# A change to a kernel

A Trainium2 kernel in Tile for eight cores. Each change is traced through the code before it is run; then its result is given, and at the end why.

## The inputs

From the reference program:

~~~python
kernel_name = 'mk_conv_preact_d2_conv_nchw32_a29c12'
~~~

The reference program's inputs, by name, type and shape, before any split over the cores:

~~~text
x: bfloat16 [16, 32, 256, 256]
L0_conv_w_c1: bfloat16 [8, 32]
L0_conv_w_c2: bfloat16 [128, 8]
L0_conv_weight1: bfloat16 [4, 32, 32, 3, 3]
L0_conv_weight2: bfloat16 [4, 32, 32, 3, 3]
L0_conv_weight3: bfloat16 [4, 32, 32, 3, 3]
L1_conv_weight: bfloat16 [32, 32, 64, 64]
L1_conv_bias: bfloat16 [32, 1, 1]
~~~

## The kernel

This version passes the check below.

~~~python
import numpy as np
from concourse import mybir, bass
from concourse.bass import RemoteDMATransfer, Dst
from concourse.libnrt import PhysicalAddress, get_dma_mask_from_physical, logical_to_physical_core_id
from concourse.kernels.custom_comms.mesh import tile_mesh_alltoall_device
BF = mybir.dt.bfloat16
F32 = mybir.dt.float32
ALU = mybir.AluOpType
ACTF = mybir.ActivationFunctionType
AX = mybir.AxisListType
GROUPS = [list(range(8))]
WP = 260
NI = 2
def input_shard_spec():
    return {"x": (("core_a", "core_b", "hbm"), None, None, None)}
def _tables():
    t = {}
    cm = np.arange(128) % 32
    p2 = np.arange(128) % 32
    t["a1"] = np.concatenate(
        [(p2[:, None] // 2 == cm[None, :] // 2) / 8.0, (p2[:, None] == cm[None, :]) / 4.0], 1)
    t["id128"] = np.eye(128)
    t["i4"] = (p2[:, None] == np.arange(32)[None, :]) * 1.0
    t["m4"] = (np.arange(128)[:, None] // 32 == np.arange(4)[None, :]) * 1.0
    k = np.arange(64)
    kh = (k // 8) * 8 + (k % 2) * 4 + (k % 8) // 2 + 96
    kw = np.arange(64) + 96
    h = np.arange(256)
    ah = 2 * np.pi * ((h[:, None] * kh[None, :]) % 256) / 256
    bw = 2 * np.pi * ((h[:, None] * kw[None, :]) % 256) / 256
    f1 = np.concatenate([np.cos(ah), np.sin(ah)], 1)
    t["f1"] = f1.reshape(128, 2, 128).reshape(128, 256)
    f2c = np.concatenate([np.cos(bw), np.sin(bw)], 1)
    f2s = np.concatenate([-np.sin(bw), np.cos(bw)], 1)
    f2 = np.stack([f2c, f2s], 1).reshape(2, 128, 2, 128)
    t["f2"] = f2.transpose(1, 0, 2, 3).reshape(128, 512)
    cb = np.stack([np.cos(bw) + np.sin(bw), np.cos(bw) - np.sin(bw)], 0)
    t["cb"] = cb.transpose(2, 0, 1).reshape(64, 512)
    g = np.stack([np.cos(ah), np.sin(ah)], 0).reshape(2, 128, 2, 64)
    t["gm"] = g.transpose(0, 3, 2, 1).reshape(128, 256)
    return {n: np.ascontiguousarray(a, dtype=np.float32) for n, a in t.items()}
def kernel(tc, ins, outs):
    nc = tc.nc
    x, out = ins["x"], outs[0]
    w5 = ins["L1_conv_weight"]
    V, S, G, T = nc.vector, nc.scalar, nc.gpsimd, nc.tensor
    pid = nc.sync.partition_id()
    with tc.tile_pool(name="dram", bufs=1, space=bass.MemoryType.DRAM) as dp, \
         tc.tile_pool(name="sb", bufs=1) as sp, \
         tc.tile_pool(name="psc", bufs=3, space=bass.MemoryType.PSUM) as psc, \
         tc.tile_pool(name="psl", bufs=2, space=bass.MemoryType.PSUM) as psl:
        def conv_ps():
            return psc.tile([128, 4, 256], F32, name="cps", tag="cps")
        def l1_ps():
            return psl.tile([128, 512], F32, name="lps", tag="lps")
        raws = {}
        def load_chunk(i, q, engines):
            h = q // 2
            if q % 2 == 0:
                raws[i, h] = sp.tile([128, 32, WP], BF, name="raw", tag="big", bufs=4)
            t = raws[i, h]
            v = x[i].rearrange("c (m g) w -> g c m w", g=4)
            o = (q % 2) * 16
            for g in range(4):
                engines[g % len(engines)].dma_start(
                    out=t[32 * g:32 * g + 32, o:o + 16, 2:258], in_=v[g, :, q * 16:q * 16 + 16, :])
        for q in range(4):
            load_chunk(0, q, [nc.sync])
        dum = sp.tile([128, 2], F32, name="dum")
        V.memset(dum[:], 1.0)
        S.activation(dum[:, 1:2], dum[:, 0:1], ACTF.Sqrt)
        tab = {n: nc.inline_tensor(a, name="tab_" + n) for n, a in _tables().items()}
        def const(n, dt, shape):
            t = sp.tile(shape, dt, name="c_" + n)
            G.dma_start(t[:], tab[n][:])
            return t
        a1 = const("a1", F32, [128, 256])
        wc1b = sp.tile([32, 8], BF, name="wc1b")
        G.dma_start(out=wc1b[:], in_=ins["L0_conv_w_c1"].rearrange("k c -> c k"))
        wc2b = sp.tile([8, 4, 32], BF, name="wc2b")
        wc2v = ins["L0_conv_w_c2"].rearrange("(o e) k -> k e o", e=4)
        for e in range(4):
            G.dma_start(out=wc2b[:, e, :], in_=wc2v[:, e, :])
        m4 = const("m4", F32, [128, 4])
        i4 = const("i4", BF, [128, 32])
        wnat = []
        for ci, nm in enumerate(("L0_conv_weight1", "L0_conv_weight2", "L0_conv_weight3")):
            t = sp.tile([128, 288], BF, name=f"wnat{ci}")
            nc.sync.dma_start(out=t[:], in_=ins[nm].rearrange("e o c a b -> (e o) (c a b)"))
            wnat.append(t)
        biasb = sp.tile([128, 1], BF, name="biasb")
        for g in range(4):
            nc.sync.dma_start(out=biasb[32 * g:32 * g + 32, :], in_=ins["L1_conv_bias"].rearrange("o a b -> o (a b)"))
        Z = sp.tile([128, 260], BF, name="Z")
        V.memset(Z[:], 0.0)
        def ring(n, r):
            t = sp.tile([128, r, WP], BF, name=n)
            if n != "xB":
                G.memset(t[:, :, 0:2], 0.0)
                G.memset(t[:, :, 258:260], 0.0)
            return t
        xB, g1, d1, g2, d2 = ring("xB", 8), ring("g1", 12), ring("d1", 12), ring("g2", 8), ring("d2", 12)
        Wc = [sp.tile([128, 3, 3, 2, 32], BF, name=f"Wc{i}") for i in range(NI)]
        for i in range(NI):
            G.memset(Wc[i][:], 0.0)
        f1 = const("f1", BF, [128, 256])
        f2 = const("f2", BF, [128, 512])
        id128 = const("id128", BF, [128, 128])
        cb = const("cb", BF, [64, 512])
        gm = const("gm", BF, [128, 256])
        ND, NA = 20, 4
        bnst = [sp.tile([128, 32, 6], F32, name=f"bnst{i}") for i in range(NI)]
        acc = [sp.tile([128, 2, 4], F32, name=f"acc{i}") for i in range(NI)]
        def stats_dve(i, q, k):
            t, o = raws[i, q // 2], (q % 2) * 16
            V.bn_stats(bnst[i][:, q * 5 + k, :], t[:, o + 2 * k:o + 2 * k + 2, 2:258])
        def stats_act(i, q):
            t, o = raws[i, q // 2], (q % 2) * 16
            src = t[:, o + 10:o + 16, 2:258]
            j1 = sp.tile([128, 6, 256], BF, name="junk", tag="recv1")
            S.activation(j1[:], src, ACTF.Copy, accum_out=acc[i][:, 0, q:q + 1])
            S.activation(j1[:], src, ACTF.Square, accum_out=acc[i][:, 1, q:q + 1])
        gns, cbias = [], []
        def rsqrt(a):
            V.tensor_scalar(a, a, 1e-5, None, ALU.add)
            S.activation(a, a, ACTF.Sqrt)
            S.activation(dum[:, 1:2], dum[:, 0:1], ACTF.Exp)
            V.reciprocal(a, a)
        def weights(i):
            mv = sp.tile([128, 2], F32, name=f"mv{i}")
            V.bn_aggr(mv[:], bnst[i][:, 0:ND, :])
            s2 = sp.tile([128, 2], F32, name=f"s2_{i}")
            sa = sp.tile([128, 2], F32, name=f"sa_{i}")
            V.reduce_sum(sa[:], acc[i][:], axis=AX.X)
            V.tensor_tensor(s2[:, 1:2], mv[:, 0:1], mv[:, 0:1], ALU.mult)
            V.tensor_tensor(s2[:, 1:2], s2[:, 1:2], mv[:, 1:2], ALU.add)
            V.tensor_copy(s2[:, 0:1], mv[:, 0:1])
            V.tensor_scalar(s2[:], s2[:], 40.0 / 64.0, None, ALU.mult)
            V.scalar_tensor_tensor(s2[:], sa[:], 1.0 / 16384.0, s2[:], ALU.mult, ALU.add)
            ps = l1_ps()
            T.matmul(ps[:, 0:2], a1[:, 0:128], s2[:], start=True, stop=True)
            T.matmul(ps[:, 2:3], a1[:, 128:256], s2[:, 0:1], start=True, stop=True)
            yield
            gs = sp.tile([128, 3], F32, name=f"gs{i}")
            V.tensor_copy(gs[:], ps[:, 0:3])
            gn = sp.tile([128, 2], F32, name=f"gn{i}")
            gap = sp.tile([128, 1], F32, name=f"gap{i}")
            V.tensor_copy(gn[:, 0:1], gs[:, 0:1])
            V.tensor_tensor(gn[:, 1:2], gs[:, 0:1], gs[:, 0:1], ALU.mult)
            V.tensor_tensor(gn[:, 1:2], gs[:, 1:2], gn[:, 1:2], ALU.subtract)
            rsqrt(gn[:, 1:2])
            V.tensor_scalar(gap[:], gs[:, 2:3], gn[:, 0:1], gn[:, 1:2], ALU.subtract, ALU.mult)
            gns.append(gn)
            ps2 = l1_ps()
            T.matmul(ps2[0:8, 0:1], wc1[:], gap[0:32, :], start=True, stop=True)
            yield
            hT = sp.tile([8, 1], F32, name=f"hT{i}")
            V.tensor_scalar(hT[:], ps2[0:8, 0:1], 0.0, None, ALU.max)
            ps3 = l1_ps()
            for g in range(4):
                for e in range(4):
                    T.matmul(ps3[32 * g:32 * g + 32, e:e + 1], wc2[:, e], hT[:], start=True, stop=True)
            yield
            mx = sp.tile([128, 1], F32, name=f"mx{i}")
            V.reduce_max(mx[:], ps3[:, 0:4], axis=AX.X)
            lg = sp.tile([128, 4], F32, name=f"lg{i}")
            V.tensor_scalar(lg[:], ps3[:, 0:4], mx[:], None, ALU.subtract)
            ex = sp.tile([128, 4], F32, name=f"ex{i}")
            sm = sp.tile([128, 1], F32, name=f"sm{i}")
            S.activation(ex[:], lg[:], ACTF.Exp, scale=1.0 / 30.0)
            for h in range(2):
                zv = Z[:, 0:64].rearrange("p (j w) -> p j w", w=2)
                V.tensor_scalar(raws[i, h][:, :, 0:2], zv, gn[:, 0:1], None, ALU.add)
                V.tensor_scalar(raws[i, h][:, :, 258:260], zv, gn[:, 0:1], None, ALU.add)
            V.reduce_sum(sm[:], ex[:], axis=AX.X)
            V.reciprocal(sm[:], sm[:])
            V.tensor_tensor(ex[:], ex[:], m4[:], ALU.mult)
            cf = sp.tile([128, 1], F32, name=f"cf{i}")
            V.reduce_sum(cf[:], ex[:], axis=AX.X)
            V.tensor_tensor(cf[:], cf[:], sm[:], ALU.mult)
            D = sp.tile([128, 32], BF, name=f"D{i}")
            V.tensor_scalar(D[:], i4[:], cf[:], None, ALU.mult)
            mb = sp.tile([128, 2], BF, name=f"mb{i}")
            V.tensor_copy(mb[:, 0:1], gn[:, 0:1])
            V.tensor_tensor(mb[:, 1:2], gn[:, 0:1], mb[:, 0:1], ALU.subtract)
            yield
            pw = conv_ps()
            for ci in range(3):
                wv = wnat[ci][:].rearrange("p (c k) -> p c k", k=9)
                for r in range(2):
                    for ky in range(3):
                        g = ky + r
                        for kx in range(3):
                            o = (kx * 2 + r) * 32
                            T.matmul(pw[32 * g:32 * g + 32, ci, o:o + 32], wv[:, :, ky * 3 + kx], D[:],
                                     start=True, stop=True)
            pv = pw[:, 0:3, 0:192].rearrange("p i (k r o) -> p i k r o", k=3, r=2)
            for pr, r in ((slice(0, 96), 0), (slice(32, 64), 1), (slice(64, 128), 1)):
                V.tensor_scalar(Wc[i][pr, 0, :, r, :], pv[pr, 0, :, r, :], gn[pr, 1:2], None, ALU.mult)
            for ci in (1, 2):
                for pr, r in ((slice(0, 96), 0), (slice(32, 64), 1), (slice(64, 128), 1)):
                    S.copy(Wc[i][pr, ci, :, r, :], pv[pr, ci, :, r, :])
            yield
            pb = l1_ps()
            for half in range(2):
                for dx in range(3):
                    T.matmul(pb[64 * half:64 * half + 64, 0:2], Wc[i][:, 0, dx].rearrange("p r o -> p (r o)"), mb[:],
                             start=(dx == 0), stop=(dx == 2))
            yield
            cbi = sp.tile([128, 1], F32, name=f"cbi{i}")
            V.reduce_sum(cbi[:], pb[:, 0:2], axis=AX.X)
            V.tensor_scalar(cbi[:], cbi[:], -1.0, None, ALU.mult)
            cbias.append(cbi)
        def first_stats():
            for q in range(4):
                for k in range(5):
                    stats_dve(0, q, k)
                stats_act(0, q)
        bias = sp.tile([128, 1], F32, name="bias")
        V.tensor_copy(bias[:], biasb[:])
        wc1 = sp.tile([32, 8], F32, name="wc1")
        V.tensor_copy(wc1[:], wc1b[:])
        wc2 = sp.tile([8, 4, 32], F32, name="wc2")
        V.tensor_copy(wc2[:], wc2b[:])
        nbias = sp.tile([128, 1], F32, name="nbias")
        V.tensor_scalar(nbias[:], bias[:], -1.0, None, ALU.mult)
        W2 = sp.tile([128, 4, 64, 64], BF, name="W2")
        G.memset(W2[:], 0.0)
        def build_w2(hf):
            wn = sp.tile([128, 2, 32, 64], BF, name="wn", tag="av")
            for s2 in range(2):
                for s in (2 * hf, 2 * hf + 1):
                    nc.sync.dma_start(out=wn[32 * s2:32 * s2 + 32, s % 2],
                                      in_=w5[:, :, bass.ds(pid * 8 + (4 * s2 + s), 1), :].rearrange("c o x y -> c o (x y)"))
                    if s2 or s:
                        row = 64 - pid * 8 - (4 * s2 + s)
                    else:
                        row = ((8 - pid) % 8) * 8
                    nc.sync.dma_start(out=wn[64 + 32 * s2:96 + 32 * s2, s % 2],
                                      in_=w5[:, :, bass.ds(row, 1), :].rearrange("c o x y -> c o (x y)"))
            for s2 in range(2):
                for s in (2 * hf, 2 * hf + 1):
                    G.tensor_copy(W2[32 * s2:32 * s2 + 32, s, :, 32 * s2:32 * s2 + 32],
                                  wn[32 * s2:32 * s2 + 32, s % 2].rearrange("c o y -> c y o"))
                    pr = slice(64 + 32 * s2, 96 + 32 * s2)
                    sv = wn[pr, s % 2].rearrange("c o y -> c y o")
                    G.tensor_copy(W2[pr, s, 0:1, 32 * s2:32 * s2 + 32], sv[:, 0:1, :])
                    G.tensor_copy(W2[pr, s, 1:64, 32 * s2:32 * s2 + 32], sv[:, 63:0:-1, :])
        def segs(j0, j1, *mods):
            j = j0
            while j < j1:
                n = min([j1 - j] + [m - (j + off) % m for off, m in mods])
                yield j, n
                j += n
        def load_res(i, v):
            xr = sp.tile([128, 8, 256], BF, name="xr", tag="xr", bufs=3)
            vr = x[i][:, 1:253, :].rearrange("c (m g) w -> g c m w", g=4)
            lo, hi = max(8 * v, 1), min(8 * v + 8, 64)
            if hi > lo:
                for g in range(4):
                    nc.sync.dma_start(out=xr[32 * g:32 * g + 32, lo - 8 * v:hi - 8 * v, :],
                                      in_=vr[g, :, lo - 1:hi - 1, :])
            if v == 0:
                nc.sync.dma_start(out=xr[96:128, 0, :], in_=x[i, :, 0, :])
            if v == 8:
                for g in range(3):
                    nc.sync.dma_start(out=xr[32 * g:32 * g + 32, 0, :], in_=x[i, :, 253 + g, :])
            return xr
        def make_xb(i, u):
            lo, hi = max(4 * u, 1), min(4 * u + 4, 65)
            for j, n in segs(lo, hi, (-1, 32)):
                S.copy(xB[0:64, j % 8:j % 8 + n, :], raws[i, (j - 1) // 32][64:128, (j - 1) % 32:(j - 1) % 32 + n, :])
            lo, hi = 4 * u, min(4 * u + 4, 64)
            if hi > lo:
                V.tensor_copy(xB[64:128, lo % 8:lo % 8 + hi - lo, :], raws[i, lo // 32][0:64, lo % 32:lo % 32 + hi - lo, :])
            mean = gns[i][:, 0:1]
            if u == 0:
                V.tensor_scalar(xB[0:64, 0, :], Z[0:64, :], mean[0:64], None, ALU.add)
            if u == 16:
                V.tensor_scalar(xB[64:128, 0, :], Z[64:128, :], mean[64:128], None, ALU.add)
        def mms(i, ci, u, A, B, bmax):
            ps = conv_ps()
            for b in range(2):
                j0 = 4 * u + 2 * b
                if j0 > 64:
                    break
                hi = min(j0 + 2, 65)
                ha, hb = A(max(j0, 1), hi), B(j0, min(hi, bmax + 1))
                for k in range(max(len(ha), len(hb))):
                    for dx in range(3):
                        w = Wc[i][:, ci, dx].rearrange("p r o -> p (r o)")
                        for half, hs in ((0, ha), (1, hb)):
                            if k < len(hs):
                                j, n, t, o = hs[k]
                                T.matmul(ps[64 * half:64 * half + 64, j - 4 * u:j - 4 * u + n, :], w,
                                         t[:, o:o + n, 1 + dx:257 + dx], start=(dx == 0), stop=(dx == 2))
            return ps
        def src_ring(t, r):
            return lambda a, b: [(j, n, t, j % r) for j, n in segs(a, b, (0, r))]
        def src_raw(i):
            return lambda a, b: [(j, n, raws[i, (j - 1) // 32], (j - 1) % 32) for j, n in segs(a, b, (-1, 32))]
        def conv1(i, u):
            ps = mms(i, 0, u, src_raw(i), src_ring(xB, 8), 64)
            cbi = cbias[i]
            def ev(pr, j, n):
                S.activation(g1[pr, j % 12:j % 12 + n, 2:258], ps[pr, j - 4 * u:j - 4 * u + n, :], ACTF.Identity,
                             bias=cbi[pr, :])
            if u == 0:
                ev(slice(0, 128), 1, 3)
                ev(slice(96, 128), 0, 1)
                V.memset(g1[64:96, 0, 2:258], 0.0)
            elif u < 16:
                ev(slice(0, 128), 4 * u, 4)
            else:
                ev(slice(0, 96), 64, 1)
                V.memset(g1[96:128, 64 % 12, 2:258], 0.0)
            if u < 16:
                o = 4 * u % 12
                V.tensor_copy(d1[0:64, o:o + 4, :], g1[64:128, o:o + 4, :])
            for j, n in segs(max(4 * u, 1), min(4 * u + 4, 65), (0, 12), (-1, 12)):
                V.tensor_copy(d1[64:128, (j - 1) % 12:(j - 1) % 12 + n, :], g1[0:64, j % 12:j % 12 + n, :])
        def conv2(i, u):
            ps = mms(i, 1, u, src_ring(g1, 12), src_ring(d1, 12), 63)
            if u == 0:
                S.copy(g2[:, 1:4, 2:258], ps[:, 1:4, :])
                S.copy(g2[64:128, 0, 2:258], ps[64:128, 0, :])
                V.memset(g2[0:64, 0, 2:258], 0.0)
            elif u < 16:
                o = 4 * u % 8
                S.copy(g2[:, o:o + 4, 2:258], ps[:])
            else:
                S.copy(g2[0:64, 0, 2:258], ps[0:64, 0, :])
                V.memset(g2[64:128, 0, 2:258], 0.0)
            for j, n in segs(max(4 * u, 1), min(4 * u + 4, 65), (0, 8), (0, 12)):
                V.tensor_copy(d2[64:128, j % 12:j % 12 + n, :], g2[0:64, j % 8:j % 8 + n, :])
            if u < 16:
                for j, n in segs(4 * u, 4 * u + 4, (0, 8), (1, 12)):
                    V.tensor_copy(d2[0:64, (j + 1) % 12:(j + 1) % 12 + n, :], g2[64:128, j % 8:j % 8 + n, :])
        x1d = [dp.tile([32, 65, 4, 256], BF, name=f"x1d{i}", addr_space="Local") for i in range(NI)]
        st2 = [sp.tile([128, 2, 18], F32, name=f"st2_{i}") for i in range(NI)]
        for i in range(NI):
            G.memset(st2[i][:], 0.0)
        def conv3(i, u, xr):
            ps = mms(i, 2, u, src_ring(d2, 12), src_ring(g2, 8), 64)
            dv = x1d[i][:].rearrange("c j g w -> g c j w")
            o = 4 * (u % 2)
            def add(pr, s, col):
                t = xr[pr, s.start + o:s.stop + o, :]
                V.scalar_tensor_tensor(t, ps[pr, s, :], bias[pr, :], t, ALU.add, ALU.add,
                                       accum_out=st2[i][pr, 0, col:col + 1])
                jk = sp.tile([128, 4, 256], BF, name="jk", tag="jk")
                S.activation(jk[pr, s, :], t, ACTF.Square, bias=nbias[pr, :], accum_out=st2[i][pr, 1, col:col + 1])
            if u == 0:
                add(slice(0, 128), slice(1, 4), 0)
                add(slice(96, 128), slice(0, 1), 17)
            elif u < 16:
                add(slice(0, 128), slice(0, 4), u)
            else:
                add(slice(0, 96), slice(0, 1), 16)
            if u == 1:
                for g in range(4):
                    nc.sync.dma_start(out=dv[g, :, 1:8, :], in_=xr[32 * g:32 * g + 32, 1:8, :])
                nc.sync.dma_start(out=dv[3, :, 0, :], in_=xr[96:128, 0, :])
            elif u == 16:
                for g in range(3):
                    nc.sync.dma_start(out=dv[g, :, 64, :], in_=xr[32 * g:32 * g + 32, 0, :])
            elif u % 2 == 1:
                v = u // 2
                for g in range(4):
                    nc.sync.dma_start(out=dv[g, :, 8 * v:8 * v + 8, :], in_=xr[32 * g:32 * g + 32, :, :])
        x1T = {}
        def load_x1t(i, hc, e):
            if e == 0:
                x1T[i, hc] = sp.tile([128, 16, 2, 256], BF, name="x1T", tag="big", bufs=4)
            src = x1d[i][:].rearrange("c j g w -> c (j g) w")[:, 3:259, :].rearrange("c (p t) w -> p c t w", t=2)
            nc.sync.dma_start(out=x1T[i, hc][16 * e:16 * e + 16], in_=src[16 * e:16 * e + 16, 16 * hc:16 * hc + 16])
        xrs = {}
        def conv_all(hook, piece):
            for t in range(17 + 17 + 3):
                for i in range(NI):
                    s = t - 17 * i
                    if not 0 <= s < 20:
                        continue
                    if s == 0:
                        make_xb(i, 0)
                    if s < 17:
                        conv1(i, s)
                        if s + 1 < 17:
                            make_xb(i, s + 1)
                        piece()
                    if 0 <= s - 2 < 17:
                        conv2(i, s - 2)
                        piece()
                    if 0 <= s - 3 < 17:
                        conv3(i, s - 3, xrs[i, (s - 3) // 2])
                        piece()
                    if s % 2 == 1 and s // 2 <= 8:
                        xrs[i, s // 2] = load_res(i, s // 2)
                    done = (s - 4) // 2 if s < 19 else 8
                    was = (s - 5) // 2
                    for hc, first in ((0, 12), (1, 17)):
                        if s >= first:
                            for e in range(0 if s == first else was, done):
                                load_x1t(i, hc, e)
                hook(t)
        r2s = {}
        def gn2(i):
            s2 = sp.tile([128, 2], F32, name=f"s22_{i}")
            V.reduce_sum(s2[:], st2[i][:], axis=AX.X)
            V.tensor_scalar(s2[:], s2[:], 1.0 / 16384.0, None, ALU.mult)
            V.tensor_tensor(s2[:, 0:1], s2[:, 0:1], bias[:], ALU.subtract)
            ps = l1_ps()
            T.matmul(ps[:, 0:2], a1[:, 0:128], s2[:], start=True, stop=True)
            yield
            gs = sp.tile([128, 2], F32, name=f"gs2{i}")
            V.tensor_copy(gs[:], ps[:, 0:2])
            r2 = sp.tile([128, 1], F32, name=f"r2{i}")
            V.tensor_tensor(r2[:], gs[:, 0:1], gs[:, 0:1], ALU.mult)
            V.tensor_tensor(r2[:], gs[:, 1:2], r2[:], ALU.subtract)
            rsqrt(r2[:])
            V.tensor_scalar(r2[:], r2[:], 1.0 / 65536.0, None, ALU.mult)
            r2s[i] = r2
        AT, spec, recv1, mixed, recv2, Tp, Vt = ({} for _ in range(7))
        def st1(i, c0):
            if c0 == 0:
                AT[i] = sp.tile([128, 2, 128, 32], BF, name="AT", tag="av")
            xt = x1T[i, c0 // 16]
            ps = l1_ps()
            pv = ps[:].rearrange("p (a c k) -> p a c k", a=2, c=2)
            for wt in range(2):
                for c in range(2):
                    for t in range(2):
                        T.matmul(pv[:, wt, c, :], xt[:, c0 % 16 + c, t, wt * 128:wt * 128 + 128],
                                 f1[:, t * 128:t * 128 + 128], start=(t == 0), stop=(t == 1))
            o = AT[i][:, :, :, c0:c0 + 2]
            iv = pv.rearrange("p a c k -> p a k c")
            if c0 % 4 == 0:
                S.copy(o, iv)
            else:
                V.tensor_copy(o, iv)
        f2v = f2[:].rearrange("p (a b f) -> p a b f", a=2, b=2)
        def st2p(i, q0):
            if q0 == 0:
                spec[i] = sp.tile([128, 8, 256], BF, name="spec", tag="spec")
            ps = l1_ps()
            for q in range(8):
                for e in range(2):
                    n = 0
                    for wt in range(2):
                        for cs in range(2):
                            k0 = cs * 64 + 2 * (q0 + q)
                            T.matmul(ps[64 * e:64 * e + 64, q * 64:q * 64 + 64],
                                     AT[i][:, wt, k0:k0 + 2, :].rearrange("p s c -> p (s c)"),
                                     f2v[:, wt, cs, 64 * e:64 * e + 64], start=(n == 0), stop=(n == 3))
                            n += 1
            o = spec[i][:, q0 // 4:q0 // 4 + 2, :].rearrange("p a f -> p (a f)")
            S.activation(o, ps[:], ACTF.Copy, scale=r2s[i][:])
        def a2a1(i):
            recv1[i] = sp.tile([128, 8, 256], BF, name="recv1", tag="recv1")
            tile_mesh_alltoall_device(tc, recv1[i][:], spec[i][:], replica_groups=GROUPS)
        def mix(i, spl):
            if spl == 0:
                mixed[i] = sp.tile([128, 8, 128], BF, name="mixed", tag="mixed")
            ps = l1_ps()
            pv = ps[:].rearrange("p (k b) -> p k b", k=64)
            for sph in range(2):
                s = spl * 2 + sph
                for kw in range(64):
                    T.matmul(pv[64 * sph:64 * sph + 64, kw, :], W2[:, s, kw, :],
                             recv1[i][:, :, s * 64 + kw], start=True, stop=True)
            V.tensor_copy(mixed[i][:, :, spl * 64:spl * 64 + 64].rearrange("p r f -> p f r"), pv)
        def a2a2(i):
            recv2[i] = sp.tile([128, 8, 128], BF, name="recv2", tag="recv2")
            tile_mesh_alltoall_device(tc, recv2[i][:], mixed[i][:], replica_groups=GROUPS)
        def tpose(i, r0):
            if r0 == 0:
                Tp[i] = sp.tile([64, 64, 32], BF, name="Tp", tag="spec")
            ps = l1_ps()
            for r in range(2):
                for spl in range(2):
                    n = (r * 2 + spl) * 128
                    T.matmul(ps[0:64, n:n + 128], recv2[i][:, r0 + r, spl * 64:spl * 64 + 64], id128[:],
                             start=True, stop=True)
            S.copy(Tp[i][:, r0 * 8:r0 * 8 + 16, :].rearrange("p k o -> p (k o)"), ps[0:64, :])
        def inv_a(i, o0):
            if o0 == 0:
                Vt[i] = sp.tile([128, 32, 256], BF, name="Vt", tag="av")
            ps = l1_ps()
            for o in range(2):
                for v in range(2):
                    T.matmul(ps[64 * v:64 * v + 64, o * 256:o * 256 + 256], Tp[i][:, :, o0 + o],
                             cb[:, v * 256:v * 256 + 256], start=True, stop=True)
            S.copy(Vt[i][:, o0:o0 + 2, :].rearrange("p o w -> p (o w)"), ps[:])
        def inv_b(i, o0, t):
            xt = x1T[i, o0 // 16]
            ps = l1_ps()
            T.matmul(ps[:], gm[:, t * 128:t * 128 + 128],
                     Vt[i][:, o0:o0 + 2, :].rearrange("p o w -> p (o w)"), start=True, stop=True)
            xv = xt[:, o0 % 16:o0 % 16 + 2, t, :]
            V.tensor_tensor(xv, ps[:].rearrange("p (o w) -> p o w", o=2), xv, ALU.add)
        NS = 4
        rbuf = sp.tile([128, NS, 7, 512], BF, name="rbuf")
        oall = out.rearrange("(r i) c (p t) w -> i c p r (t w)", i=NI, t=2)
        oown = out.rearrange("(r i) c (p t) w -> r i p c (t w)", i=NI, t=2)
        def gather(i, c_lo, c_hi):
            def xch(c):
                return x1T[i, c // 16][:, c % 16].rearrange("p t w -> p (t w)")
            with tc.collective(replica_groups=GROUPS, shared_outs=[rbuf[:]], sems=2 * NS, alternate_barrier_sems=True) as cc:
                for arm in tc.SwitchCoreId([mybir.EngineType.Pool], n=128):
                    r = arm.logical % 8
                    phys = [logical_to_physical_core_id(arm.logical - r + s, arm.node_id_4) for s in range(8)]
                    pas = [PhysicalAddress.from_phys(p, node_id=arm.node_id_4) for p in phys]
                    if r == 0:
                        masks = [get_dma_mask_from_physical(arm.pa.phys, p) for p in phys]
                        tot = sum(bin(get_dma_mask_from_physical(p, arm.pa.phys)).count("1") for p in phys[1:])
                        free = 0xffff
                        eng = {}
                        for s in sorted(range(1, 8), key=lambda s: bin(masks[s]).count("1")):
                            e = masks[s] & free
                            eng[s] = e & -e
                            free &= ~eng[s]
                        cc.wait_entry_barrier(synchronizes=[rbuf[:]])
                        def credit(c):
                            k = c % NS
                            sem = cc.sems[NS + k]
                            cc.remote_sem_update(sem, pid=pas[1].pnc, routing_id=pas[1].rid, dma_engine_mask=eng[1],
                                                 release=[rbuf[:, k]])
                            cc.remote_dma_fused([RemoteDMATransfer(
                                dma_engine_mask=eng[s],
                                dst=Dst(rid=pas[s].rid, pnc=pas[s].pnc, write_sem=sem.sem)) for s in range(2, 8)])
                        for c in range(c_lo, c_hi):
                            k = c % NS
                            if c % 4 == 0:
                                nc.gpsimd.dma_start(out=oown[0, i][:, c:c + 4, :],
                                                    in_=x1T[i, c // 16][:, c % 16:c % 16 + 4].rearrange("p c t w -> p c (t w)"))
                            cc.wait_inc(cc.sems[k], tot, acquire=[rbuf[:, k]])
                            nc.gpsimd.dma_start(out=oall[i, c][:, 1:8, :], in_=rbuf[:, k])
                            if c - 1 >= c_lo and c - 1 + NS < c_hi:
                                credit(c - 1)
                    else:
                        mask = get_dma_mask_from_physical(arm.pa.phys, phys[0])
                        for c in range(c_lo, c_hi):
                            k = c % NS
                            if c - NS >= c_lo:
                                cc.wait_inc(cc.sems[NS + k], 1, block_collective=True)
                            cc.remote_dma(rbuf[:, k, r - 1, :], xch(c), remote_sem=cc.sems[k],
                                          pid=pas[0].pnc, routing_id=pas[0].rid, dma_engine_mask=mask)
        def schedule():
            first_stats()
            for _ in weights(0):
                pass
            slots = [[] for _ in range(111)]
            def put(k, f):
                slots[k].append(f)
            w1 = weights(1)
            for n in range(7):
                put(34 + 2 * n, lambda: next(w1, None))
            g2n = gn2(0)
            at = 63
            put(at - 2, lambda: next(g2n, None))
            put(at, lambda: next(g2n, None))
            for n in range(16):
                put(at + n // 4, lambda n=n: st1(0, 2 * n))
            at += 4
            for n in range(4):
                put(at + n // 2, lambda n=n: st2p(0, 8 * n))
            at += 2
            put(at, lambda: a2a1(0))
            at += 4
            for n in range(2):
                put(at + n, lambda n=n: mix(0, n))
            put(at + 1, lambda: a2a2(0))
            at += 6
            for n in range(4):
                put(at + n // 2, lambda n=n: tpose(0, 2 * n))
            at += 2
            for n in range(17):
                if n < 16:
                    put(at + n // 2, lambda n=n: inv_a(0, 2 * n))
                if n:
                    for t in range(2):
                        put(at + n // 2, lambda n=n, t=t: inv_b(0, 2 * n - 2, t))
            put(at + 9, lambda: gather(0, 0, 26))
            turn = iter(slots)
            def piece():
                for f in next(turn):
                    f()
            def hook(t):
                if t in (0, 2, 4, 6):
                    load_chunk(1, t // 2, [nc.sync])
                if t in (1, 8):
                    build_w2(t // 8)
                if 3 <= t <= 10:
                    q, k = (t - 3) // 2, (t - 3) % 2
                    for n in ((0, 1, 2) if k == 0 else (3, 4)):
                        stats_dve(1, q, n)
                    if k:
                        stats_act(1, q)
            conv_all(hook, piece)
            g2n = gn2(1)
            next(g2n, None)
            for n in range(16):
                st1(1, 2 * n)
                if n == 2:
                    next(g2n, None)
            for n in range(4):
                st2p(1, 8 * n)
            a2a1(1)
            gather(0, 26, 29)
            mix(1, 0)
            mix(1, 1)
            a2a2(1)
            gather(0, 29, 32)
            for n in range(4):
                tpose(1, 2 * n)
            for n in range(17):
                if n < 16:
                    inv_a(1, 2 * n)
                if n:
                    inv_b(1, 2 * n - 2, 0)
                    inv_b(1, 2 * n - 2, 1)
            gather(1, 0, 32)
        ET = mybir.EngineType
        with tc.manual_schedule(engines={ET.PE, ET.DVE, ET.Activation, ET.SP}):
            schedule()
~~~

## The check

Each version is built for the chip and then run in the instruction-level simulator with its race detector on. The run must end, and the outputs must be finite and agree with the reference within bounds. A version can fail by a data race, a semaphore race, a deadlock, NaN or inf, wrong values, a read of memory that it has not written, or a refusal by the build. The simulator fills memory that was never written with NaN and refuses most reads of bytes that still belong to an earlier tile. Tile gives a tile its slot at its first write; tiles of one tag take their slots in the order in which the code first writes them, while other ready work may be reordered; a deadlock over slots is found when the kernel is built.

## Change 1, to the kernel above

~~~diff
--- before.py
+++ after.py
@@ -113,7 +113,7 @@
         acc = [sp.tile([128, 2, 4], F32, name=f"acc{i}") for i in range(NI)]
         def stats_dve(i, q, k):
             t, o = raws[i, q // 2], (q % 2) * 16
-            V.bn_stats(bnst[i][:, q * 5 + k, :], t[:, o + 2 * k:o + 2 * k + 2, 2:258])
+            V.bn_stats(bnst[i][:, q * (5, 8)[i] + k, :], t[:, o + 2 * k:o + 2 * k + 2, 2:258])
         def stats_act(i, q):
             t, o = raws[i, q // 2], (q % 2) * 16
             src = t[:, o + 10:o + 16, 2:258]
@@ -128,15 +128,17 @@
             V.reciprocal(a, a)
         def weights(i):
             mv = sp.tile([128, 2], F32, name=f"mv{i}")
-            V.bn_aggr(mv[:], bnst[i][:, 0:ND, :])
+            V.bn_aggr(mv[:], bnst[i][:, 0:(ND, 32)[i], :])
             s2 = sp.tile([128, 2], F32, name=f"s2_{i}")
             sa = sp.tile([128, 2], F32, name=f"sa_{i}")
-            V.reduce_sum(sa[:], acc[i][:], axis=AX.X)
+            if i == 0:
+                V.reduce_sum(sa[:], acc[i][:], axis=AX.X)
             V.tensor_tensor(s2[:, 1:2], mv[:, 0:1], mv[:, 0:1], ALU.mult)
             V.tensor_tensor(s2[:, 1:2], s2[:, 1:2], mv[:, 1:2], ALU.add)
             V.tensor_copy(s2[:, 0:1], mv[:, 0:1])
-            V.tensor_scalar(s2[:], s2[:], 40.0 / 64.0, None, ALU.mult)
-            V.scalar_tensor_tensor(s2[:], sa[:], 1.0 / 16384.0, s2[:], ALU.mult, ALU.add)
+            if i == 0:
+                V.tensor_scalar(s2[:], s2[:], 40.0 / 64.0, None, ALU.mult)
+                V.scalar_tensor_tensor(s2[:], sa[:], 1.0 / 16384.0, s2[:], ALU.mult, ALU.add)
             ps = l1_ps()
             T.matmul(ps[:, 0:2], a1[:, 0:128], s2[:], start=True, stop=True)
             T.matmul(ps[:, 2:3], a1[:, 128:256], s2[:, 0:1], start=True, stop=True)
@@ -340,6 +342,12 @@
         st2 = [sp.tile([128, 2, 18], F32, name=f"st2_{i}") for i in range(NI)]
         for i in range(NI):
             G.memset(st2[i][:], 0.0)
+        late = []
+        def squares():
+            while late:
+                i, pr, s, t, col = late.pop(0)
+                jk = sp.tile([128, 4, 256], BF, name="jk", tag="jk")
+                S.activation(jk[pr, s, :], t, ACTF.Square, bias=nbias[pr, :], accum_out=st2[i][pr, 1, col:col + 1])
         def conv3(i, u, xr):
             ps = mms(i, 2, u, src_ring(d2, 12), src_ring(g2, 8), 64)
             dv = x1d[i][:].rearrange("c j g w -> g c j w")
@@ -348,8 +356,7 @@
                 t = xr[pr, s.start + o:s.stop + o, :]
                 V.scalar_tensor_tensor(t, ps[pr, s, :], bias[pr, :], t, ALU.add, ALU.add,
                                        accum_out=st2[i][pr, 0, col:col + 1])
-                jk = sp.tile([128, 4, 256], BF, name="jk", tag="jk")
-                S.activation(jk[pr, s, :], t, ACTF.Square, bias=nbias[pr, :], accum_out=st2[i][pr, 1, col:col + 1])
+                late.append((i, pr, s, t, col))
             if u == 0:
                 add(slice(0, 128), slice(1, 4), 0)
                 add(slice(96, 128), slice(0, 1), 17)
@@ -385,14 +392,16 @@
                         make_xb(i, 0)
                     if s < 17:
                         conv1(i, s)
-                        if s + 1 < 17:
-                            make_xb(i, s + 1)
                         piece()
                     if 0 <= s - 2 < 17:
                         conv2(i, s - 2)
                         piece()
+                    squares()
                     if 0 <= s - 3 < 17:
                         conv3(i, s - 3, xrs[i, (s - 3) // 2])
+                    if s + 1 < 17:
+                        make_xb(i, s + 1)
+                    if 0 <= s - 3 < 17:
                         piece()
                     if s % 2 == 1 and s // 2 <= 8:
                         xrs[i, s // 2] = load_res(i, s // 2)
@@ -554,9 +563,9 @@
                 slots[k].append(f)
             w1 = weights(1)
             for n in range(7):
-                put(34 + 2 * n, lambda: next(w1, None))
+                put((38, 39, 41, 42, 43, 44, 45)[n], lambda: next(w1, None))
             g2n = gn2(0)
-            at = 63
+            at = 57
             put(at - 2, lambda: next(g2n, None))
             put(at, lambda: next(g2n, None))
             for n in range(16):
@@ -590,13 +599,11 @@
                     load_chunk(1, t // 2, [nc.sync])
                 if t in (1, 8):
                     build_w2(t // 8)
-                if 3 <= t <= 10:
-                    q, k = (t - 3) // 2, (t - 3) % 2
-                    for n in ((0, 1, 2) if k == 0 else (3, 4)):
-                        stats_dve(1, q, n)
-                    if k:
-                        stats_act(1, q)
+                if 3 <= t <= 13:
+                    for n in range(3 * (t - 3), min(3 * (t - 2), 32)):
+                        stats_dve(1, n // 8, n % 8)
             conv_all(hook, piece)
+            squares()
             g2n = gn2(1)
             next(g2n, None)
             for n in range(16):
~~~

### Trace

1. Hunks in order.
 - `stats_dve`: column of `bnst[i]` becomes `q * (5, 8)[i] + k`.
 - `weights`: `bn_aggr` takes 20 or 32 records; `sa`, the 40/64 scale and the ScalarE term apply to image 0 only.
 - A `late` list and `squares()`; tag `jk`, `st2[i][:, 1, col]`.
 - `conv3.add`: the Square is queued instead of issued.
 - `conv_all`: `make_xb(i, s+1)` moves behind `conv3`; `squares()` stands before `conv3`; the conv3 `piece()` follows `make_xb`.
 - `schedule`: slots of `weights(1)` become 38, 39, 41..45; `at` drops from 63 to 57.
 - `hook`: image 1 gets 32 `bn_stats` calls over t = 3..13 and no `stats_act`.
 - `squares()` after `conv_all`.

2. Statistics indices. For i = 1, `stats_dve(1, n // 8, n % 8)` with n = 0..31 writes column q*8+k = n. t=3 gives 0, 1, 2; t=8 gives 15, 16, 17; t=13 gives 30, 31 (the bound is min(33, 32)). `bnst` is `[128, 32, 6]`, so column 31 fits. Rows are `o + 2k : o + 2k + 2`: k = 7 in an odd q gives 30:32, inside the 32-row tile. Each call covers 512 elements, the size used before. Every column in `0:32` is written.

3. Does each chunk arrive before its stats are issued? `load_chunk(1, q)` is traced at hooks 0, 2, 4, 6. q=1 starts at n=8 (t=5), q=2 at n=16 (t=8), q=3 at n=24 (t=11). Each load precedes its reads in trace order, and the tracked tile access supplies the wait.

4. Arithmetic of image 1. All 64 rows of 256 are in `bn_aggr`, with equal record counts. `s2[:,1]` = mean² + var = E[x²], and `s2[:,0]` = mean. No 40/64 factor is due, since no rows are left to `acc`. Image 0 keeps 5 calls per chunk, 20 records, plus 6 rows per chunk on ScalarE: 40 + 24 = 64 rows. `sa` and `acc[1]` have no read for i = 1; both reads of `sa` are inside `if i == 0`. So nothing unwritten is read.

5. Slot arithmetic. Pieces: t=0 → slot 0; t=1 → 1; t=2 → 2, 3; t=3..16 take three each, 4..45; t=14 holds 37, 38, 39; t=15 holds 40..42; t=16 holds 43..45. At t=17, image 0 takes 46, 47 and image 1's `conv1(1,0)` is followed by 48. t=18: 49, 50, 51. t=19: 52 (conv3(0,16)), 53, 54. t=20: 55, 56, 57. In total 2 × 51 = 102 pieces, below 111.

6. Does `weights(1)` start after its last statistic and end before its first user? The last stats are in hook(13); slot 38 is in t=14. The generator has six yields, hence seven `next` calls, the seventh at slot 45, still in t=16. The first users are `make_xb(1, 0)` (it needs `gns[1]` and the raw borders) and `conv1(1, 0)` (it needs `Wc[1]` and `cbias[1]`), both in t=17. Closed, with only slots 46 and 47 between.

7. Does an l1 PSUM tile held over a yield lose its buffer? Tag `lps` has two. In slots 38..45 only `weights(1)` uses it, and each tile is read in the step after its writes, before or around the next allocation. `gn2(0)` holds one from slot 55 to 57; slot 56 is empty, and in slot 57 the `next(g2n)` was put before the `st1` calls. `pw` is written and read inside one step of tag `cps`.

8. Moved `make_xb`. Trace of s = 0: `make_xb(0)`, `conv1(0)`, then `make_xb(1)` writing rows 4..7. s = 7: conv1 reads rows 28..31 (ring 4..7); `make_xb(8)` then writes ring 0..3. s = 15: `make_xb(16)` writes ring row 0 after `conv1(15)`. s = 16: 17 < 17 is false. For s > 16 the test is also false, although it no longer sits under `if s < 17`. Each batch still precedes `conv1(s+1)`. Neither `conv2` nor `conv3` touches xB. The images share xB, but image 0's last reader is `conv1(0,16)` at t=16 and `make_xb(1,0)` comes at t=17.

9. Could `make_xb` now read a `raws` tile after `x1T` replaced it? `load_x1t` for hc 0 starts at s=12, behind `make_xb(13)` in that trip. `make_xb(13)` reads rows from 51 up, so `raws[i,1]`. hc 1 begins at s=17, after the last `make_xb`. Closed for both images.

10. Deferred squares. The tuple holds i, pr, s, t and col by value, so unpacking restores image and column. Does `xr` survive? Tile v is loaded at s=2v+1; conv3 of u=2v+1 runs at s=2v+4 and its square at s=2v+5; the slot is retaken by the third later load, s=2v+7. At the crossing: v=7 of image 0 loads at t=15, v=8 at t=17, (1,0) at t=18, and (1,1) at t=20 retakes v=7's slot. `conv3(0,15)` is at t=18, and image 1's trip in the same t calls `squares()`. v=8's slot is retaken at t=22; its square is issued at t=19. No access follows the replacement, so no cycle.

11. Are the `xr` values changed between add and square? The next conv3 on that tile writes the other four rows (`o = 4 * (u % 2)`), and the stores only read it. At u=0, rows 1:4 and row 0 on partitions 96..127 are queued with columns 0 and 17, as before. The Square sees the same finished sums.

12. Does `gn2(0)` at slot 55 read all of `st2[0]`? `conv3(0,16)` queues its square at t=19 in image 0's trip; image 1's trip (s=2) calls `squares()` after `conv2(1,0)`. That is before slot 55, the first piece of t=20. For image 1, `conv3(1,16)` at t=36 is flushed by the added `squares()` before `gn2(1)` begins. Both reduce complete columns.

13. Earlier transform of image 0. `st1(0)` runs at slots 57..60. x1T needs e = 0..7 of both halves: at s=12 hc 0 loads 0..3; at s=17 hc 1 loads 0..5; s=18 adds 6; s=19 has done=8 and was=7, adding 7. All are issued at t=19, after the store of u=16. `r2s[0]` is set in slot 57, and `st2p` needs it at 61. Then a2a1 63, mix 67/68, a2a2 68, tpose 73/74, inverse 75..83, gather 84, all below 102. Inside slot 68, mix(0,1) was put before a2a2.

14. Tags `av`, `spec`, `recv1`: order is wn, wn, AT[0], Vt[0], AT[1], Vt[1]; then spec, Tp; then the image-0 junk tiles before recv1. `build_w2` ends at t=8. The collectives keep their order on every core, so their semaphore counts do not move. No new large tile appears, so space does not grow.

15. Queue order of ScalarE under the manual schedule: a deferred Square waits for a VectorE add issued a trip earlier, and that add waits for matmuls issued earlier. The Trainium skill states that ScalarE and VectorE queues are strict FIFO; no backward wait arises.

16. Weighing. No fault found. The riskiest new access is the early read of `st2[0]` in `gn2(0)` at slot 55; it closes on `squares()` in image 1's trip at t=19. Next is `weights(1)` ending at slot 45, closed by `make_xb(i, 0)` at t=17. The remaining doubt is the never-written `acc[1]` and `sa_1`, which no instruction reads. The forecast is a pass.

Verdict before the run: it passes the check (chance of passing: 90 in 100).

### Result

The version passed the check.

## Why change 1 passed

A near version read memory that it had not written, or went out of bounds:

~~~text
concourse.bass_interp.WorkerFailure: Worker process crashed during simulation: 1 (exit code 1), 2 (exit code 1), 3 (exit code 1), 4 (exit code 1), 5 (exit code 1), 6 (exit code 1), 7 (exit code 1), 8 (exit code 1)
Worker 1 raised RuntimeError: Attempt to read data for sbuf tensor bnst1_182 (id: 32) accessed memory that's partially uninitialized
(The other workers' errors are in this exception's `raised`, and on stderr.)
~~~

From that version to this one:

~~~diff
--- before.py
+++ after.py
@@ -564,7 +564,7 @@
             w1 = weights(1)
             for n in range(7):
-                put(34 + 2 * n, lambda: next(w1, None))
+                put((38, 39, 41, 42, 43, 44, 45)[n], lambda: next(w1, None))
             g2n = gn2(0)
-            at = 63
+            at = 57
             put(at - 2, lambda: next(g2n, None))
             put(at, lambda: next(g2n, None))
~~~

The likeliest break was `bn_aggr` in `weights(1)`, which now reads `bnst[i][:, 0:(ND, 32)[i], :]`, all 32 records. The hook writes them through `range(3 * (t - 3), min(3 * (t - 2), 32))`, and records 30 and 31 appear only in `hook(13)`, which runs after all pieces of t = 13.

Pieces take slot 0 at t = 0, slot 1 at t = 1, slots 2 and 3 at t = 2, then three per trip. So t = 13 holds 34, 35, 36 and t = 14 holds 37, 38, 39. The near version's `put(34 + 2 * n, ...)` starts the generator in slot 34, before that hook. Its message, a read of `bnst1_182` "partially uninitialized", fits records 30 and 31, though it names no columns. The passing version starts in slot 38, after all 32 writes.

In the kernel before the change slot 34 was safe: statistics ended at t = 10 and only 20 records were read.

The seventh `next` falls in slot 45 at t = 16, before `make_xb(1, 0)` at t = 17. That never-written bytes are refused comes from the check and the message. That the read waits only for writes traced before it follows from how dependencies are recorded, instruction by instruction in trace order. The near version also had `at = 63`; that line plays no part in its message.

On a chip. No chip run of this version is shown, and a pass in the simulator leaves that open.

The trace in hindsight. The forecast was right. Step 6 decided it: the last statistics are in `hook(13)`, slot 38 lies in t = 14, and seven `next` calls end at slot 45. Step 5's slot table recounts correctly. Step 16 ranks the `st2[0]` read first, but the near version failed on the `bnst[1]` read, and step 16 names only the end of `weights(1)`.

Step 4 is false in "both reads of `sa`": `reduce_sum` writes `sa`, and one instruction, `scalar_tensor_tensor`, reads it; its conclusion stands. The pass settles the doubt about the unread `acc[1]` and `sa_1` for the simulator.

To carry over. When a change spreads the writes of a statistics buffer over more loop trips and widens its reader, number the schedule slots and check that the reader's first slot follows the hook holding the last write, and that its last slot still precedes the first user.
